# A change to a kernel

A Trainium2 kernel in raw Bass. Each change is traced through the code before it is run; then its result is given, and at the end why.

## The inputs

From the reference program:

~~~python
kernel_name = 'mk_xattn_ffn_d1_seqx_r4_aa7a8a'
~~~

The reference program's inputs, by name, type and shape:

~~~text
x: float32 [4, 512, 512]
ctx_2048: float32 [4, 512, 512]
L0_xattn_ln_w: float32 [512]
L0_xattn_ln_b: float32 [512]
L0_xattn_wq: float32 [2048, 512]
L0_xattn_wq_scale: float32 []
L0_xattn_q_in_scale: float32 [512]
L0_xattn_wqx: float32 [2048, 512]
L0_xattn_wqx_scale: float32 []
L0_xattn_qx_in_scale: float32 [512]
L0_xattn_wk: float32 [1024, 512]
L0_xattn_wk_scale: float32 []
L0_xattn_k_in_scale: float32 [512]
L0_xattn_wv: float32 [1024, 512]
L0_xattn_wv_scale: float32 []
L0_xattn_v_in_scale: float32 [512]
L0_xattn_w_kv_x: float32 [2048, 512]
L0_xattn_qln_w: float32 [128]
L0_xattn_qln_b: float32 [128]
L0_xattn_kln_w: float32 [128]
L0_xattn_kln_b: float32 [128]
L0_xattn_qxln_w: float32 [128]
L0_xattn_qxln_b: float32 [128]
L0_xattn_kxln_w: float32 [128]
L0_xattn_kxln_b: float32 [128]
L0_xattn_wproj: float32 [512, 4096]
L0_xattn_proj_w_scale: float32 []
L0_xattn_proj_in_scale: float32 []
L0_xattn_proj_smooth: float32 [4096]
L0_ffn_wq_gate: int32 [1408, 512]
L0_ffn_s_gate: float32 [1408]
L0_ffn_wq_up: int32 [1408, 512]
L0_ffn_s_up: float32 [1408]
L0_ffn_wq_down: int32 [512, 1408]
L0_ffn_s_down: float32 [512]
~~~

## The kernel

This version passes the check below. Parts that the changes do not touch are left out, as marked.

~~~python
from contextlib import ExitStack
import numpy as np
import concourse.bass as bass
from concourse import mybir
F32 = mybir.dt.float32
BF16 = mybir.dt.bfloat16
I16 = mybir.dt.int16
I32 = mybir.dt.int32
ALU = mybir.AluOpType
ACT = mybir.ActivationFunctionType
AX_X = mybir.AxisListType.X
P = 128
B, T, DM = 4, 512, 512
NTOK = B * T
G, D = 8, 128
HPG = 2
NH = G * HPG
CH = DM // P
TT = T // P
HID = 1408
HC = HID // P
SETS = 4
GW = 8 * D
HEADS = 2 * HPG
UNITS = HEADS * TT
TILES = 2 * TT
EPS = 1e-5
FP8_MAX = 448.0
EXPONENT = 0x7F80
MIN_BINADE = 2.0 ** -6
KEEP4 = 24.0
FREE = 1
W_FREE = 2
Z_FREE = 2 * 2
COLS = {}
# ... lines 36 to 39 left out
NCOLS = sum(n for _, n in COLS.values())
def block_kernel(nc, x, ctx_t, w_group, w_proj, w_gate, w_up, w_down, cols, s_down, out):
    x_tiles = x.rearrange("(b t p) d -> b p t d", b=B, p=P)
# ... lines 43 to 45 left out
    heads_dram = nc.dram_tensor("quantised_heads", (B, G, P, HEADS * T), BF16, kind="Internal").ap()
    stack = ExitStack()
    with stack:
        def sb(name, shape, dt):
            return stack.enter_context(nc.sbuf_tensor(name, shape, dt))
        def psum(name):
            return stack.enter_context(nc.psum_tensor(name, [P, 512], F32))
        def sem(name):
            return stack.enter_context(nc.semaphore(name))
# ... lines 55 to 62 left out
        pscale = sb("pscale", [P, 1], F32)
# ... lines 64 to 78 left out
            def __init__(self, region):
                self.region, self.at = region, 0
            def __call__(self, shape, dt):
                n = int(np.prod(shape)) * (2 if dt in (F32, I32) else 1)
                v = self.region[:, self.at:self.at + n]
                self.at += n
                if dt != BF16:
                    v = v.bitcast(dt)
                if len(shape) == 1:
                    return v
                names = "abcde"[:len(shape)]
                return v.rearrange(f"p ({' '.join(names)}) -> p {' '.join(names)}",
                                   **{k: s for k, s in zip(names[1:], shape[1:])})
        def c_(name, i=0, n=1):
            at = COLS[name][0] + i
            return col[:, at:at + n]
        carve = Carve(wide)
        xq = carve([SETS, CH, NTOK], BF16)
        ctx_hi = carve([CH, NTOK], BF16)
        ctx_lo = carve([CH, NTOK], BF16)
        PART, PAR = CH * GW, 2 * CH * GW
        w_bf = carve([2 * PAR], BF16)
        carve = Carve(wide)
        wp = carve([G * HEADS, DM], BF16)
        wgu = carve([CH, 2 * HID], BF16)
        wd = carve([HC, DM], BF16)
        stage = carve([2, 4096], F32)
        h_hi = carve([HC, T], BF16)
        h_lo = carve([HC, T], BF16)
        zt_hi = carve([CH, T], BF16)
        zt_lo = carve([CH, T], BF16)
        carve = Carve(stage.rearrange("p a b -> p (a b)").bitcast(BF16))
        silu = carve([2, T], F32)
        hid = carve([2, T], F32)
        scaled = carve([2, DM], F32)
        carve = Carve(local)
        x_in = carve([2, TT, DM], F32)
        z1 = carve([TT, DM], F32)
        z2 = carve([TT, DM], F32)
        y4 = carve([2, SETS * T], BF16)
        mag4 = carve([SETS * T], BF16)
        sum4 = carve([SETS * T], BF16)
        ctx_raw = carve([NTOK], F32)
# ... lines 122 to 124 left out
        carve = Carve(local)
# ... lines 126 to 129 left out
        pt_hi = carve([2, TT, T], BF16)
        pt_lo = carve([2, TT, T], BF16)
        heads = carve([HEADS, T], BF16)
        y = carve([2, T], BF16)
        mag = carve([T], BF16)
        summed = carve([T], BF16)
        sq = carve([3 * D], F32)
        qn = carve([2, 3 * D], F32)
        qk_full = carve([3 * D], F32)
        p_exp = carve([2, T], F32)
        p_norm = carve([2, T], F32)
        carve = Carve(local)
        heads_in = carve([G, HEADS, T], BF16)
        x1 = carve([2 * TT * DM], F32)
        x_res = carve([TT, DM], F32)
        z3 = carve([TT, DM], F32)
        y_out = carve([2, DM], F32)
        sdown = carve([DM], F32)
        ps_s = [psum(f"ps_s{i}") for i in range(2)]
        ps_pt = [psum(f"ps_pt{i}") for i in range(2)]
        ps_pj = [psum(f"ps_pj{i}") for i in range(2)]
        ps_qt = psum("ps_qt")
        ps_o = psum("ps_o")
        ps_up = [ps_qt, ps_o]
        def raw(c):
            return w_raw[:, bass.ds((c % 2) * GW, GW)]
        waited_act = sem("waited_act")
        waited_dve = sem("waited_dve")
        cols_in = sem("cols_in")
        ident_zero = sem("ident_zero")
        ones_set = sem("ones_set")
        const_ready = sem("const_ready")
        scales_ready = sem("scales_ready")
        x_loaded = sem("x_loaded")
        ctx_loaded = sem("ctx_loaded")
        ctx_hi_done = sem("ctx_hi_done")
        ctx_lo_done = sem("ctx_lo_done")
# ... lines 167 to 187 left out
        qn_done = sem("qn_done")
        qt_done = sem("qt_done")
        full_done = sem("full_done")
# ... lines 191 to 202 left out
        heads_stored = sem("heads_stored")
        stage_loaded = [sem(f"stage_loaded{i}") for i in range(2)]
        stage_done = sem("stage_done")
        sdown_in = sem("sdown_in")
        heads_back = sem("heads_back")
        x_back = sem("x_back")
        pj_done = sem("pj_done")
# ... lines 210 to 213 left out
        gate_done = sem("gate_done")
        up_done = sem("up_done")
        silu_done = sem("silu_done")
        hid_done = sem("hid_done")
        hhi_done = sem("hhi_done")
        hlo_done = sem("hlo_done")
        down_done = sem("down_done")
        scaled_done = sem("scaled_done")
        out_ready = sem("out_ready")
        out_stored = [sem(f"out_stored{i}") for i in range(2)]
        LN_STEPS = 2 * TT
        QUANT_STEPS = 4
        N_STAGE, PROJ_PIECES, GATE_UP_PIECES = 10, 4, 4
        SLOTS = B * UNITS
        GROUP_TILES = B * TILES
        GROUP_HEADS = B * HEADS
        MAX_LAG, EXP_LAG, SUM_LAG, NORM_LAG = 1, 1, 2, 2
        TURN_LAG, HI_LAG, LO_LAG = 3, 4, 4
        PV_LAG, Y_LAG, QUANT_LAG, STORE_LAG = 6, 9, 10, 11
        SQ_LAG, VAR_LAG, QN_LAG = 1, 1, 2
        QT_LAG, QK_LAG, REST_LAG = 5, 6, 6
        PREP_FIRST, PREP_STEP = 4, 10
        SUMS_LAG, CENTRE_LAG, SCALE_LAG, W_HI_LAG, W_LO_LAG = 2, 2, 3, 4, 5
        TAIL = 4 + STORE_LAG
        STAGE_SLOTS = [SLOTS - UNITS + 2 + 3 * n for n in range(PROJ_PIECES)]
        CONVERT_LAG = 6
        def slots(last):
            return range(SLOTS + (TAIL if last else 0))
        def unit_at(slot, lag, first):
            u = slot - lag
            return [u] if u < SLOTS and (u >= 0 or not first) else []
        def head_at(slot, lag, first):
            u = slot - lag - (TT - 1)
            return [u // TT] if u % TT == 0 and u < SLOTS and (u >= 0 or not first) else []
        def tile_at(slot, lag, first, last):
            k, odd = divmod(slot - lag - 1, 2)
            n = GROUP_TILES - TILES if last else GROUP_TILES
            return [k] if not odd and k < n and (k >= 0 or not first) else []
        def prep_at(slot, lag, last):
            return [c for c in range(CH) if PREP_FIRST + PREP_STEP * c + lag == slot and not last]
        def tile_place(k):
            return (k // TILES + 1) % 2, k % TILES
        def stage_pieces(wp_d, wg_d, wu_d, wd_d):
            pieces = []
            wp_v = wp_d.rearrange("(f p) n -> p f n", p=P)
            for i in range(4):
                pieces.append((wp_v[:, 8 * i:8 * i + 8], wp[:, 8 * i:8 * i + 8], 0.0))
            for k, src in enumerate((wg_d, wu_d)):
                v = src.rearrange("(c p) n -> p c n", p=P)
                for i in range(2):
                    pieces.append((v[:, 2 * i:2 * i + 2], wgu[:, 2 * i:2 * i + 2, k * HID:(k + 1) * HID], -128.0))
            v = wd_d.rearrange("(c p) n -> p c n", p=P)
            pieces.append((v[:, 0:6], wd[:, 0:6], -128.0))
            pieces.append((v[:, 6:HC], wd[:, 6:HC], -128.0))
            return pieces
        block = stack.enter_context(nc.Block())
        @block.sync
        def _(sp):
            for first in (x_loaded, w_loaded, heads_stored, *out_stored):
                sp.sem_inc(first, 16 * FREE)
            sp.dma_start(col[:], cols).then_inc(cols_in, 16)
            def load_x(b):
                sp.wait_ge(x_loaded, 16 * (b + FREE))
                sp.wait_ge(ln_z, 2 * b - 3 + Z_FREE)
                x_dst = local[:, bass.ds((b % 2) * (2 * TT * DM), 2 * TT * DM)].bitcast(F32)
                sp.dma_start(x_dst.rearrange("p (t d) -> p t d", t=TT),
                             x_tiles[bass.ds(b, 1)].rearrange("o p t d -> (o p) t d")).then_inc(x_loaded, 16)
            def load_chunks(b):
                sp.wait_ge(w_loaded, 16 * (b + FREE))
                sp.wait_ge(w_ready, b - 1 + W_FREE)
                sp.dma_start(raw(b), wg_chunks[0, bass.ds(b, 1)].rearrange("o p n -> (o p) n")).then_inc(w_loaded, 16)
                sp.wait_ge(ctx_lo_done, b + FREE)
                sp.dma_start(ctx_raw[:], ctx_chunks[bass.ds(b, 1)].rearrange("o p t -> (o p) t")).then_inc(ctx_loaded, 16)
            load_x(0)
# ... lines 288 to 291 left out
            def stage_load(n):
                src, dst, _ = pieces[n]
                if n >= 2:
                    sp.wait_ge(stage_done, n - 1)
                rows, width = src.shape[1], src.shape[2]
                view = stage[:, n % 2, 0:rows * width].bitcast(src.dtype)
                sp.dma_start(view.rearrange("p (r w) -> p r w", w=width), src).then_inc(stage_loaded[n % 2], 16)
            pieces = stage_pieces(w_proj, w_gate, w_up, w_down)
            def group(g, first, last):
                for slot in slots(last):
                    for c in prep_at(slot, -PREP_FIRST, last):
                        sp.wait_ge(w_loaded, 16 * (CH * g + CH + c + FREE))
                        sp.wait_ge(w_ready, CH * g + CH + c - 1 + W_FREE)
                        src = wg_chunks[bass.ds(g + 1, 1), c].rearrange("o p n -> (o p) n")
                        sp.dma_start(raw(c), src).then_inc(w_loaded, 16)
                    for H in head_at(slot, STORE_LAG, first):
                        if H % HEADS == HEADS - 1:
                            sp.wait_ge(heads_done, GROUP_HEADS * g + H + 1)
                            dst = heads_dram[H // HEADS % B, bass.ds(g + H // GROUP_HEADS, 1)]
                            sp.dma_start(dst.rearrange("o p n -> (o p) n"), heads.rearrange("p h t -> p (h t)"))\
                                .then_inc(heads_stored, 16)
                    if last and slot in STAGE_SLOTS:
                        if slot == STAGE_SLOTS[0]:
                            sp.wait_ge(proj_done, GROUP_TILES * G)
                        stage_load(STAGE_SLOTS.index(slot))
            group(0, True, False)
            with sp.Fori(1, G - 1) as g:
                group(g, False, False)
            group(G - 1, False, True)
            sp.wait_ge(heads_done, B * HEADS * G)
            sp.dma_start(sdown[:], s_down).then_inc(sdown_in, 16)
            sp.wait_ge(heads_stored, 16 * (B * G + FREE))
            sp.dma_start(heads_in.rearrange("p g h t -> p g (h t)"),
                         heads_dram[0].rearrange("g p n -> p g n")).then_inc(heads_back, 16)
            sp.dma_start(x_res[:], x_tiles[0]).then_inc(x_back, 16)
            for n in range(PROJ_PIECES, N_STAGE):
                stage_load(n)
            def store(b, tt):
                sp.wait_ge(out_ready, TT * b + tt + 1)
                dst = out_tiles[b, tt] if isinstance(b, int) else out_tiles[bass.ds(b, 1), tt].rearrange("o p d -> (o p) d")
                sp.dma_start(dst, y_out[:, tt % 2]).then_inc(out_stored[tt % 2], 16)
            with sp.Fori(1, B) as b:
                sp.wait_ge(pj_done, TT * b)
                sp.dma_start(heads_in.rearrange("p g h t -> p g (h t)"),
                             heads_dram[bass.ds(b, 1)].rearrange("o g p n -> p (o g) n")).then_inc(heads_back, 16)
                sp.wait_ge(x1_done, TT * b)
                sp.dma_start(x_res[:], x_tiles[bass.ds(b, 1)].rearrange("o p t d -> (o p) t d")).then_inc(x_back, 16)
                for tt in range(TT):
                    store(b - 1, tt)
            for tt in range(TT):
                store(B - 1, tt)
            for stored in out_stored:
                sp.wait_ge(stored, 16 * (B * TT // 2 + FREE))
        @block.tensor
        def _(pe):
            mm, tr = nc.tensor.matmul, nc.tensor.transpose
            pe.wait_ge(const_ready, 1)
            with pe.Fori(0, B) as b:
                pe.wait_ge(ln_z, 2 * b + 2 + Z_FREE)
                for c in range(CH):
# ... lines 352 to 355 left out
                    last.then_inc(zt_done, 1)
            def w_at(par, part, c, at, n):
                start = part * PART + c * GW + at
                return w_bf[:, bass.ds(par * PAR, PAR)][:, start:start + n]
            def project(b, i, half, par, t):
                c0 = i % TT
                tok = slice(b * T + c0 * P, b * T + (c0 + 1) * P)
                dst = ps_pj[i % 2]
                if half == 0 and not (isinstance(t, int) and t < 2):
                    pe.wait_ge(qn_done, t - 1)
                cross = i >= TT
                jobs = []
                if not cross:
                    jobs.append((0, 256, [(xq[:, 0, c, tok], c, part) for c in range(CH) for part in range(2)]))
                    jobs.append((256, 128, [(xq[:, 2, c, tok], c, part) for c in range(CH) for part in range(2)]))
                    jobs.append((384, 128, [(xq[:, 3, c, tok], c, part) for c in range(CH) for part in range(2)]))
                else:
                    jobs.append((0, 256, [(xq[:, 1, c, tok], c, part) for c in range(CH) for part in range(2)]))
                    jobs.append((256, 256, [(ctx_hi[:, c, tok], c, part) for c in range(CH) for part in range(2)] +
                                           [(ctx_lo[:, c, tok], c, 0) for c in range(CH)]))
                for at, n, terms in (jobs[:1] if half == 0 else jobs[1:]):
                    for k, (lhs, c, part) in enumerate(terms):
                        last = mm(dst[:, at:at + n], lhs, w_at(par, part, c, cross * 512 + at, n),
                                  start=(k == 0), stop=(k == len(terms) - 1))
                if half == 1:
                    last.then_inc(proj_done, 1)
            def turn_qk(i, t):
                pe.wait_ge(qn_done, t + 1)
                pe.wait_ge(full_done, t)
                for h in range(3):
                    last = tr(ps_qt[:, h * D:(h + 1) * D], qn[:, i % 2, h * D:(h + 1) * D], ident[:])
                last.then_inc(qt_done, 1)
            pe.wait_ge(w_ready, CH + W_FREE)
            pe.wait_ge(xq_done, B * CH)
            pe.wait_ge(ctx_lo_done, CH + FREE)
            for i in range(TILES):
                for half in range(2):
                    project(0, i, half, 0, i)
                if i >= 1:
                    turn_qk(i - 1, i - 1)
            turn_qk(TILES - 1, TILES - 1)
            def group(g, first, last):
                for slot in slots(last):
                    for u in unit_at(slot, PV_LAG + TT - 1, first):
                        H, tc = u // TT, u % TT
                        b, head = H // HEADS, H % HEADS
                        cross = head // HPG
                        if tc == 0:
                            pe.wait_ge(ptlo_done, SLOTS * g + TT * (H + 1))
                            pe.wait_ge(y_done, GROUP_HEADS * g + H + FREE)
                        vh, vl = v_hi[:, b % 2, cross, tc], v_lo[:, b % 2, cross, tc]
                        ph, pl = pt_hi[:, H % 2, tc], pt_lo[:, H % 2, tc]
                        mm(ps_o[:], vh, ph, start=(tc == 0), stop=False)
                        mm(ps_o[:], vh, pl, start=False, stop=False)
                        last_mm = mm(ps_o[:], vl, ph, start=False, stop=(tc == TT - 1))
                        if tc == TT - 1:
                            last_mm.then_inc(pv_done, 1)
                    for k in tile_at(slot, QT_LAG, first, last):
                        turn_qk(tile_place(k)[1], GROUP_TILES * g + TILES + k)
                    k, half = slot // 2, slot % 2
                    if k < (GROUP_TILES - TILES if last else GROUP_TILES):
                        b, i = k // TILES, k % TILES
                        if k == GROUP_TILES - TILES and half == 0:
                            pe.wait_ge(w_ready, CH * g + 2 * CH + W_FREE)
                        project((b + 1) % B, i, half, (g + 1) % 2 if b == B - 1 else g % 2, GROUP_TILES * g + TILES + k)
                    for u in unit_at(slot, 0, first):
                        b, head, qt = u // UNITS, u // TT % HEADS, u % TT
                        cross, hh = head // HPG, head % HPG
                        if u % (UNITS // 2) == 0:
                            pe.wait_ge(qklo_done, TILES * (B * g + b) + TT * (1 + cross))
                        if not first or u >= 2:
                            pe.wait_ge(exp_done, SLOTS * g + u - 1)
                        qs = slice(qt * P, (qt + 1) * P)
                        q_h, q_l = qk_hi[:, b % 2, cross, hh, qs], qk_lo[:, b % 2, cross, hh, qs]
                        k_h, k_l = qk_hi[:, b % 2, cross, 2], qk_lo[:, b % 2, cross, 2]
                        mm(ps_s[u % 2][:], q_h, k_h, start=True, stop=False)
                        mm(ps_s[u % 2][:], q_h, k_l, start=False, stop=False)
                        mm(ps_s[u % 2][:], q_l, k_h, start=False, stop=True).then_inc(s_done, 1)
                    for u in unit_at(slot, TURN_LAG, first):
                        pe.wait_ge(norm_done, SLOTS * g + u + 1)
                        if not first or u >= 2:
                            pe.wait_ge(ptlo_done, SLOTS * g + u - 1)
                        for tc in range(TT):
                            last_tr = tr(ps_pt[u % 2][:, tc * P:(tc + 1) * P], p_norm[:, u % 2, tc * P:(tc + 1) * P],
                                         ident[:])
                        last_tr.then_inc(pt_done, 1)
            group(0, True, False)
            with pe.Fori(1, G - 1) as g:
                group(g, False, False)
            group(G - 1, False, True)
            def out_projection(b):
                pe.wait_ge(heads_back, 16 * (b + 1))
                for tt in range(TT):
                    if tt >= 2:
                        pe.wait_ge(x1_done, TT * b + tt - 1)
                    for f in range(G * HEADS):
                        last = mm(ps_s[tt % 2][:], heads_in[:, f // HEADS, f % HEADS, tt * P:(tt + 1) * P], wp[:, f],
                                  start=(f == 0), stop=(f == G * HEADS - 1))
                    last.then_inc(pj_done, 1)
            def turn_z(b):
                pe.wait_ge(ln_z, 2 * B + b + 1 + Z_FREE)
                for tt in range(TT):
                    if tt >= 2:
                        pe.wait_ge(ztlo_done, TT * b + tt - 1)
                    for c in range(CH):
                        last = tr(ps_pt[tt % 2][:, c * P:(c + 1) * P], z3[:, tt, c * P:(c + 1) * P], ident[:])
                    last.then_inc(z3t_done, 1)
            def gate_up(b):
                pe.wait_ge(ztlo_done, TT * (b + 1))
                for m in range(HC):
                    for k, bank, signal in ((0, ps_pj[m % 2], gate_done), (1, ps_up[m % 2], up_done)):
                        if m >= 2:
                            pe.wait_ge(hid_done, HC * b + m - 1)
                        for c in range(CH):
                            w = wgu[:, c, k * HID + m * P:k * HID + (m + 1) * P]
                            mm(bank[:], w, zt_hi[:, c], start=(c == 0), stop=False)
                            last = mm(bank[:], w, zt_lo[:, c], start=False, stop=(c == CH - 1))
                        last.then_inc(signal, 1)
            def down(b, overlapped):
                pe.wait_ge(hlo_done, HC * (b + 1))
                for tt in range(TT):
                    if tt >= 2:
                        pe.wait_ge(scaled_done, TT * b + tt - 1)
                    elif overlapped:
                        pe.wait_ge(x1_done, TT * (b + 1) + tt + 3)
                    for m in range(HC):
                        ts = slice(tt * P, (tt + 1) * P)
                        mm(ps_s[tt % 2][:], h_hi[:, m, ts], wd[:, m], start=(m == 0), stop=False)
                        last = mm(ps_s[tt % 2][:], h_lo[:, m, ts], wd[:, m], start=False, stop=(m == HC - 1))
                    last.then_inc(down_done, 1)
            pe.wait_ge(stage_done, PROJ_PIECES)
            out_projection(0)
            turn_z(0)
            pe.wait_ge(stage_done, N_STAGE)
            gate_up(0)
            with pe.Fori(1, B) as b:
                out_projection(b)
                down(b - 1, True)
                turn_z(b)
                gate_up(b)
            down(B - 1, False)
        @block.scalar
        def _(act):
            a = nc.scalar.activation
            act.sem_inc(y_done, FREE)
            def weight_hi(par, c, count):
                act.wait_ge(w_scaled, count)
                act.sem_inc(waited_act, 1)
                a(w_bf[:, bass.ds(par * PAR + c * GW, GW)], raw(c), ACT.Copy).then_inc(w_hi_done, 1)
# ... lines 505 to 522 left out
            def squares(i, t):
                act.wait_ge(proj_done, t + 1)
                act.wait_ge(red_done, t)
                a(sq[:], ps_pj[i % 2][:, 0:3 * D], ACT.Square).then_inc(sq_done, 1)
            def v_part(b, i, t):
                a(v_hi[:, b % 2, i // TT, i % TT], ps_pj[i % 2][:, 3 * D:4 * D], ACT.Copy).then_inc(vhi_done, 1)
            def qk_part(b, i, t):
                act.wait_ge(qt_done, t + 1)
                act.wait_ge(qklo_done, t)
                cross, ts = i // TT, slice((i % TT) * P, (i % TT + 1) * P)
                w, bias = qscaled[:, 2 * cross:2 * cross + 1], qscaled[:, 2 * cross + 1:2 * cross + 2]
                kw, kb = ("kxln_w", "kxln_b") if cross else ("kln_w", "kln_b")
                q_in, k_in = ps_qt[:, 0:2 * D], ps_qt[:, 2 * D:3 * D]
                a(qk_hi[:, b % 2, cross, 0:2, ts], q_in.rearrange("p (h t) -> p h t", h=2), ACT.Identity, bias=bias, scale=w)
                a(qk_hi[:, b % 2, cross, 2, ts], k_in, ACT.Identity, bias=c_(kb), scale=c_(kw))
                a(qk_full[:, 0:2 * D], q_in, ACT.Identity, bias=bias, scale=w)
                a(qk_full[:, 2 * D:3 * D], k_in, ACT.Identity, bias=c_(kb), scale=c_(kw)).then_inc(full_done, 1)
            act.wait_ge(xq_done, B * CH)
            for i in range(TILES):
# ... lines 542 to 546 left out
            def convert(n):
                src, dst, offset = stage_pieces(w_proj, w_gate, w_up, w_down)[n]
                act.wait_ge(stage_loaded[n % 2], 16 * (n // 2 + 1))
                rows, width = src.shape[1], src.shape[2]
                raw = stage[:, n % 2, 0:rows * width].bitcast(src.dtype).rearrange("p (r w) -> p r w", w=width)
                a(dst, raw, ACT.Copy, bias=offset).then_inc(stage_done, 1)
            def group(g, first, last):
                for slot in slots(last):
                    for k in tile_at(slot, SQ_LAG, first, last):
                        b, i = tile_place(k)
                        t = GROUP_TILES * g + TILES + k
                        squares(i, t)
                        v_part(b, i, t)
                    for u in unit_at(slot, HI_LAG, first):
                        H, qt = u // TT, u % TT
                        act.wait_ge(pt_done, SLOTS * g + u + 1)
                        if qt == 0 and (not first or H >= 2):
                            act.wait_ge(pv_done, GROUP_HEADS * g + H - 1)
                        a(pt_hi[:, H % 2, :, qt * P:(qt + 1) * P], ps_pt[u % 2].rearrange("p (c t) -> p c t", c=TT),
                          ACT.Copy).then_inc(pthi_done, 1)
                    for k in tile_at(slot, QK_LAG, first, last):
                        qk_part(*tile_place(k), GROUP_TILES * g + TILES + k)
                    for H in head_at(slot, Y_LAG, first):
                        act.wait_ge(pv_done, GROUP_HEADS * g + H + 1)
                        if not first or H >= 2:
                            act.wait_ge(heads_done, GROUP_HEADS * g + H - 1)
                        act.sem_inc(waited_act, 1)
                        column = HEADS * (g + H // GROUP_HEADS) + H % HEADS
                        a(y[:, H % 2], ps_o[:], ACT.Copy, scale=rsmooth[:, bass.ds(column, 1)]).then_inc(y_done, 1)
                    for c in prep_at(slot, W_HI_LAG, last):
                        weight_hi((g + 1) % 2, c, CH * g + CH + c + 1)
                    for u in unit_at(slot, EXP_LAG, first):
                        act.wait_ge(max_done, SLOTS * g + u + 1)
                        if not first or u >= 2:
                            act.wait_ge(norm_done, SLOTS * g + u - 1)
                        a(p_exp[:, u % 2], ps_s[u % 2][:], ACT.Exp, bias=neg_max[:, u % 4:u % 4 + 1],
                          accum_out=p_sum[:, u % 4:u % 4 + 1]).then_inc(exp_done, 1)
                    if last and slot - CONVERT_LAG in STAGE_SLOTS:
                        convert(STAGE_SLOTS.index(slot - CONVERT_LAG))
# ... lines 586 to 591 left out
            def finish(b):
# ... lines 593 to 596 left out
                def h_part(m):
                    act.wait_ge(hid_done, HC * b + m + 1)
                    a(h_hi[:, m], hid[:, m % 2], ACT.Copy).then_inc(hhi_done, 1)
                for m in range(HC):
                    act.wait_ge(gate_done, HC * b + m + 1)
                    if m >= 2:
                        act.wait_ge(hid_done, HC * b + m - 1)
                    a(silu[:, m % 2], ps_pj[m % 2][:], ACT.Silu, scale=c_("s_gate", m)).then_inc(silu_done, 1)
                    if m >= 1:
                        h_part(m - 1)
# ... lines 607 to 610 left out
        def _(pool):
# ... lines 612 to 617 left out
            def spread_cols(v):
                return v.unsqueeze(2).to_broadcast([P, 8, D])
            def by_head(c):
                return raw(c).rearrange("p (k d) -> p k d", k=8)
            def weight_centre(c, count):
                pool.wait_ge(w_step, 2 * count)
                tt_(by_head(c), by_head(c), spread_cols(w_mean[:]), ALU.subtract).then_inc(w_centred, 1)
            def weight_scale(c, count):
                pool.wait_ge(w_centred, count)
                tt_(by_head(c), by_head(c), spread_cols(wscale[:, bass.ds(8 * c, 8)]), ALU.mult).then_inc(w_scaled, 1)
            def power(n):
                pool.wait_ge(ln_var, n + 1)
                tt_(rstd[:], spread[:], minus_half[:, 0:TT], ALU.pow).then_inc(ln_rstd, 1)
# ... lines 631 to 634 left out
            def prepare_weights(b):
                weight_centre(b, b + 1)
                weight_scale(b, b + 1)
            def rests(b):
                pool.wait_ge(w_hi_done, b + 1)
                tt_(w_bf[:, bass.ds(b * GW + PART, GW)], raw(b), w_bf[:, bass.ds(b * GW, GW)], ALU.subtract)\
                    .then_inc(w_ready, 1)
                pool.wait_ge(ctx_hi_done, b + 1)
                tt_(ctx_lo[:, bass.ds(b, 1)].rearrange("p o t -> p (o t)"), ctx_raw[:],
                    ctx_hi[:, bass.ds(b, 1)].rearrange("p o t -> p (o t)"), ALU.subtract).then_inc(ctx_lo_done, 1)
# ... lines 645 to 651 left out
            def head_power(i, t):
                pool.wait_ge(var_done, t + 1)
                tt_(head_rstd[:, i % 2, 0:3], head_var[:, i % 2, 0:3], minus_half[:, 0:3], ALU.pow).then_inc(rstd_done, 1)
            def qk_rest(b, i, t):
                pool.wait_ge(full_done, t + 1)
                cross, ts = i // TT, slice((i % TT) * P, (i % TT + 1) * P)
                tt_(qk_lo[:, b % 2, cross, :, ts], qk_full[:].rearrange("p (h t) -> p h t", h=3),
                    qk_hi[:, b % 2, cross, :, ts], ALU.subtract).then_inc(qklo_done, 1)
# ... lines 660 to 664 left out
            def group(g, first, last):
                for slot in slots(last):
                    for c in prep_at(slot, CENTRE_LAG, last):
                        weight_centre(c, CH * g + CH + c + 1)
                    for c in prep_at(slot, SCALE_LAG, last):
                        weight_scale(c, CH * g + CH + c + 1)
                    for k in tile_at(slot, VAR_LAG, first, last):
                        head_power(tile_place(k)[1], GROUP_TILES * g + TILES + k)
                    for u in unit_at(slot, NORM_LAG, first):
                        pool.wait_ge(rsum_done, SLOTS * g + u + 1)
                        if not first or u >= 2:
                            pool.wait_ge(pt_done, SLOTS * g + u - 1)
                        tt_(p_norm[:, u % 2], p_exp[:, u % 2], r_sum[:, u % 4:u % 4 + 1].to_broadcast([P, T]), ALU.mult)\
                            .then_inc(norm_done, 1)
                    for k in tile_at(slot, REST_LAG, first, last):
                        qk_rest(*tile_place(k), GROUP_TILES * g + TILES + k)
# ... lines 681 to 684 left out
            with pool.Fori(0, B) as b:
                power(2 * B + b)
                for m in range(HC):
                    pool.wait_ge(hhi_done, HC * b + m + 1)
                    tt_(h_lo[:, m], hid[:, m % 2], h_hi[:, m], ALU.subtract).then_inc(hlo_done, 1)
        @block.vector
        def _(dve):
# ... lines 692 to 716 left out
            def weight_sums(c, count):
                dve.wait_ge(w_loaded, 16 * (count + FREE))
                v.tensor_reduce(w_sum[:], raw(c).rearrange("p (k d) -> p k d", k=8), AX_X, ALU.add).then_inc(w_step, 1)
                dve.wait_ge(w_step, 2 * count - 1)
                v.tensor_tensor(w_mean[:], w_sum[:], centre[:], ALU.mult).then_inc(w_step, 1)
            def weight_lo(par, c, count):
                dve.wait_ge(w_hi_done, count)
                hi = w_bf[:, bass.ds(par * PAR + c * GW, GW)]
                lo = w_bf[:, bass.ds(par * PAR + c * GW + PART, GW)]
                v.tensor_tensor(lo, raw(c), hi, ALU.subtract).then_inc(w_ready, 1)
            def ln_stats(src):
                for tt in range(TT):
                    v.bn_stats(stats[:, tt], src(tt)).then_inc(ln_step, 1)
            def ln_variance(n):
                dve.wait_ge(ln_step, LN_STEPS * n + TT)
                dve.sem_inc(waited_dve, 1)
                for tt in range(TT):
                    v.bn_aggr(moments[:, tt], stats[:, tt]).then_inc(ln_step, 1)
                dve.wait_ge(ln_step, LN_STEPS * (n + 1))
                v.tensor_scalar(spread[:], moments[:, :, 1], EPS, None, ALU.add).then_inc(ln_var, 1)
            def ln_apply(n, src, dst):
                dve.wait_ge(ln_rstd, n + 1)
                for tt in range(TT):
                    last = v.tensor_scalar(dst[:, tt], src(tt), moments[:, tt, 0:1], rstd[:, tt:tt + 1],
                                           ALU.subtract, ALU.mult)
                last.then_inc(ln_z, 1)
            def layer_norm(n, src, dst):
                ln_stats(src)
                ln_variance(n)
                ln_apply(n, src, dst)
            def quantise(n, dst, val, magnitude, total, signal, free=None):
                at = QUANT_STEPS * n
                v.tensor_scalar(val, val, FP8_MAX, -FP8_MAX, ALU.min, ALU.max).then_inc(quant_step, 1)
                dve.wait_ge(quant_step, at + 1)
                v.tensor_scalar(magnitude.bitcast(I16), val.bitcast(I16), EXPONENT, None, ALU.bitwise_and)\
                    .then_inc(quant_step, 1)
                dve.wait_ge(quant_step, at + 2)
                v.tensor_scalar(magnitude, magnitude, MIN_BINADE, KEEP4, ALU.max, ALU.mult).then_inc(quant_step, 1)
                dve.wait_ge(quant_step, at + 3)
                v.tensor_tensor(total, val, magnitude, ALU.add).then_inc(quant_step, 1)
                dve.wait_ge(quant_step, at + 4)
                if free:
                    free()
# ... lines 760 to 764 left out
            def x_at(b):
                xb = local[:, bass.ds((b % 2) * (2 * TT * DM), 2 * TT * DM)].bitcast(F32)
                return lambda tt: xb[:, tt * DM:(tt + 1) * DM]
            def z1_at(tt):
                return z1[:, tt]
            def quantise_chunk(b, c):
                dve.wait_ge(y4_done, CH * b + c + 1)
                quantise(CH * b + c, xq[:, :, c, bass.ds(b * T, T)], y4[:, c % 2], mag4, sum4, xq_done)
            dve.wait_ge(x_loaded, 16 * (1 + FREE))
            layer_norm(0, x_at(0), z1)
            dve.wait_ge(ln_z, 1 + Z_FREE)
            layer_norm(1, z1_at, z2)
            with dve.Fori(0, B - 1) as b:
                weight_sums(b, b + 1)
                n = 2 * b + 2
                dve.wait_ge(x_loaded, 16 * (b + 2 + FREE))
                dve.sem_inc(waited_dve, 1)
                ln_stats(x_at(b + 1))
# ... lines 783 to 797 left out
            def head_variance(i, t):
                dve.wait_ge(sq_done, t + 1)
                v.tensor_reduce(sq_sum[:, i % 2, 0:3], sq[:].rearrange("p (h d) -> p h d", h=3), AX_X, ALU.add)\
                    .then_inc(red_done, 1)
                dve.wait_ge(red_done, t + 1)
                v.tensor_scalar(head_var[:, i % 2, 0:3], sq_sum[:, i % 2, 0:3], 1.0 / D, EPS, ALU.mult, ALU.add)\
                    .then_inc(var_done, 1)
            def v_rest(b, i, t):
                dve.wait_ge(vhi_done, t + 1)
                v.tensor_tensor(v_lo[:, b % 2, i // TT, i % TT], ps_pj[i % 2][:, 3 * D:4 * D],
                                v_hi[:, b % 2, i // TT, i % TT], ALU.subtract).then_inc(vlo_done, 1)
            def head_norm(i, t):
                dve.wait_ge(rstd_done, t + 1)
                if not isinstance(t, int) or t >= 2:
                    dve.wait_ge(qt_done, t - 1)
                v.tensor_tensor(qn[:, i % 2].rearrange("p (h d) -> p h d", h=3),
                                ps_pj[i % 2][:, 0:3 * D].rearrange("p (h d) -> p h d", h=3),
                                head_rstd[:, i % 2, 0:3].unsqueeze(2).to_broadcast([P, 3, D]), ALU.mult)\
                    .then_inc(qn_done, 1)
            for i in range(TILES):
                head_variance(i, i)
                v_rest(0, i, i)
                head_norm(i, i)
            def group(g, first, last):
                for slot in slots(last):
                    for c in prep_at(slot, SUMS_LAG, last):
                        weight_sums(c, CH * g + CH + c + 1)
                    for u in unit_at(slot, MAX_LAG, first):
                        dve.wait_ge(s_done, SLOTS * g + u + 1)
                        v.tensor_reduce(neg_max[:, u % 4:u % 4 + 1], ps_s[u % 2][:], AX_X, ALU.max, negate=True)\
                            .then_inc(max_done, 1)
                    for H in head_at(slot, QUANT_LAG, first):
                        head = H % HEADS
                        dve.wait_ge(y_done, GROUP_HEADS * g + H + 1 + FREE)
                        def stored():
                            if head == 0:
                                dve.wait_ge(heads_stored, 16 * (B * g + H // HEADS + FREE))
                        quantise(B * CH + GROUP_HEADS * g + H, heads[:, head], y[:, H % 2], mag, summed, heads_done, stored)
                    for u in unit_at(slot, SUM_LAG, first):
                        dve.wait_ge(exp_done, SLOTS * g + u + 1)
                        v.reciprocal(r_sum[:, u % 4:u % 4 + 1], p_sum[:, u % 4:u % 4 + 1]).then_inc(rsum_done, 1)
                    for c in prep_at(slot, W_LO_LAG, last):
                        weight_lo((g + 1) % 2, c, CH * g + CH + c + 1)
                    for k in tile_at(slot, QN_LAG, first, last):
                        head_norm(tile_place(k)[1], GROUP_TILES * g + TILES + k)
                    for k in tile_at(slot, VAR_LAG, first, last):
                        head_variance(tile_place(k)[1], GROUP_TILES * g + TILES + k)
                    for u in unit_at(slot, LO_LAG, first):
                        H, qt = u // TT, u % TT
                        dve.wait_ge(pthi_done, SLOTS * g + u + 1)
                        dst = slice(qt * P, (qt + 1) * P)
                        v.tensor_tensor(pt_lo[:, H % 2, :, dst], ps_pt[u % 2].rearrange("p (c t) -> p c t", c=TT),
                                        pt_hi[:, H % 2, :, dst], ALU.subtract).then_inc(ptlo_done, 1)
                    for k in tile_at(slot, VAR_LAG, first, last):
                        v_rest(*tile_place(k), GROUP_TILES * g + TILES + k)
            group(0, True, False)
            with dve.Fori(1, G - 1) as g:
                group(g, False, False)
            group(G - 1, False, True)
            def x1_at(b, tt):
                if isinstance(b, int):
                    at = (b % 2) * TT * DM + tt * DM
                    return x1[:, at:at + DM]
                return x1[:, bass.ds((b % 2) * (TT * DM) + tt * DM, DM)]
            def residual(b):
                dve.wait_ge(x_back, 16 * (b + 1))
                for tt in range(TT):
                    dve.wait_ge(pj_done, TT * b + tt + 1)
                    v.scalar_tensor_tensor(x1_at(b, tt), ps_s[tt % 2][:], pscale[:, 0:1], x_res[:, tt], ALU.mult, ALU.add)\
                        .then_inc(x1_done, 1)
                dve.wait_ge(x1_done, TT * (b + 1))
                dve.sem_inc(waited_dve, 1)
                layer_norm(2 * B + b, lambda tt: x1_at(b, tt), z3)
            def output(b):
                for tt in range(TT):
                    dve.wait_ge(down_done, TT * b + tt + 1)
                    v.tensor_tensor(scaled[:, tt % 2], ps_s[tt % 2][:], sdown[:], ALU.mult).then_inc(scaled_done, 1)
                    dve.wait_ge(scaled_done, TT * b + tt + 1)
                    dve.wait_ge(out_stored[tt % 2], 16 * (TT // 2 * b + tt // 2 + FREE))
                    v.tensor_tensor(y_out[:, tt % 2], scaled[:, tt % 2], x1_at(b, tt), ALU.add).then_inc(out_ready, 1)
            def hidden(b):
                for tt in range(TT):
                    dve.wait_ge(zthi_done, TT * b + tt + 1)
                    dst = slice(tt * P, (tt + 1) * P)
                    v.tensor_tensor(zt_lo[:, :, dst], ps_pt[tt % 2].rearrange("p (c t) -> p c t", c=CH), zt_hi[:, :, dst],
                                    ALU.subtract).then_inc(ztlo_done, 1)
                for m in range(HC):
                    dve.wait_ge(silu_done, HC * b + m + 1)
                    dve.wait_ge(up_done, HC * b + m + 1)
                    if m >= 2:
                        dve.wait_ge(hlo_done, HC * b + m - 1)
                    v.scalar_tensor_tensor(hid[:, m % 2], ps_up[m % 2][:], c_("s_up", m), silu[:, m % 2],
                                           ALU.mult, ALU.mult).then_inc(hid_done, 1)
            dve.wait_ge(sdown_in, 16)
            residual(0)
            hidden(0)
            with dve.Fori(1, B) as b:
                residual(b)
                output(b - 1)
                hidden(b)
            output(B - 1)
def kernel(**inputs):
    import concourse.bacc as bacc
    from concourse.bass_utils import run_bass_kernel_spmd
    a = {k: np.asarray(v) for k, v in inputs.items()}
    xa = {k[len("L0_xattn_"):]: v for k, v in a.items() if k.startswith("L0_xattn_")}
    ff = {k[len("L0_ffn_"):]: v for k, v in a.items() if k.startswith("L0_ffn_")}
    def per_group(w, n):
        return w.reshape(G, n, DM).transpose(0, 2, 1)
    kvx = xa["w_kv_x"]
    w_group = np.concatenate([per_group(xa["wq"], 256), per_group(xa["wk"], 128), per_group(xa["wv"], 128),
                              per_group(xa["wqx"], 256), per_group(kvx[:G * D], 128), per_group(kvx[G * D:], 128)], axis=2)
    order = [f for g in range(G) for f in (2 * g, 2 * g + 1, NH + 2 * g, NH + 2 * g + 1)]
    w_proj = xa["wproj"].T.reshape(2 * NH, D, DM)[order].reshape(2 * NH * D, DM)
    smooth = xa["proj_smooth"].reshape(2 * NH, D)[order]
    def column(v):
        return np.broadcast_to(v.reshape(1, 1), (P, 1))
    def chunked(v):
        return v.reshape(-1, P).T
# ... lines 917 to 937 left out
    args = [nc.dram_tensor(n, v.shape, mybir.dt.from_np(v.dtype), kind="ExternalInput").ap() for n, v in arrays.items()]
    out = nc.dram_tensor("out", (NTOK, DM), F32, kind="ExternalOutput").ap()
# ... lines 940 to 943 left out
~~~

## The check

Each version is built for the chip and then run in the instruction-level simulator with its race detector on. The run must end, and the outputs must be finite and agree with the reference within bounds. A version can fail by a data race, a semaphore race, a deadlock, NaN or inf, wrong values, a read of memory that it has not written, or a refusal by the build. The simulator fills memory that was never written with NaN and refuses most reads of bytes that still belong to an earlier tile.

## Change 1, to the kernel above

~~~diff
--- before.py
+++ after.py
@@ -102,11 +102,9 @@
         wp = carve([G * HEADS, DM], BF16)
         wgu = carve([CH, 2 * HID], BF16)
         wd = carve([HC, DM], BF16)
-        stage = carve([2, 4096], F32)
-        h_hi = carve([HC, T], BF16)
-        h_lo = carve([HC, T], BF16)
-        zt_hi = carve([CH, T], BF16)
-        zt_lo = carve([CH, T], BF16)
+        heads_in = carve([G, HEADS, T], BF16)
+        x_res = carve([TT, DM], F32)
+        stage = carve([2, 2 * HID], F32)
         carve = Carve(stage.rearrange("p a b -> p (a b)").bitcast(BF16))
         silu = carve([2, T], F32)
         hid = carve([2, T], F32)
@@ -139,18 +137,21 @@
         p_exp = carve([2, T], F32)
         p_norm = carve([2, T], F32)
         carve = Carve(local)
-        heads_in = carve([G, HEADS, T], BF16)
         x1 = carve([2 * TT * DM], F32)
-        x_res = carve([TT, DM], F32)
         z3 = carve([TT, DM], F32)
         y_out = carve([2, DM], F32)
         sdown = carve([DM], F32)
+        h_hi = carve([HC, T], BF16)
+        h_lo = carve([HC, T], BF16)
+        zt_hi = carve([CH, T], BF16)
+        zt_lo = carve([CH, T], BF16)
         ps_s = [psum(f"ps_s{i}") for i in range(2)]
         ps_pt = [psum(f"ps_pt{i}") for i in range(2)]
         ps_pj = [psum(f"ps_pj{i}") for i in range(2)]
         ps_qt = psum("ps_qt")
         ps_o = psum("ps_o")
         ps_up = [ps_qt, ps_o]
+        EARLY_BANKS = [*ps_pj, ps_qt]
         def raw(c):
             return w_raw[:, bass.ds((c % 2) * GW, GW)]
         waited_act = sem("waited_act")
@@ -223,7 +224,9 @@
         out_stored = [sem(f"out_stored{i}") for i in range(2)]
         LN_STEPS = 2 * TT
         QUANT_STEPS = 4
-        N_STAGE, PROJ_PIECES, GATE_UP_PIECES = 10, 4, 4
+        ROWS = 2 * HID // DM
+        PROJ_PIECES = -(-G * HEADS // ROWS)
+        N_STAGE = PROJ_PIECES + 2 * CH // 2 + -(-HC // ROWS)
         SLOTS = B * UNITS
         GROUP_TILES = B * TILES
         GROUP_HEADS = B * HEADS
@@ -235,8 +238,11 @@
         PREP_FIRST, PREP_STEP = 4, 10
         SUMS_LAG, CENTRE_LAG, SCALE_LAG, W_HI_LAG, W_LO_LAG = 2, 2, 3, 4, 5
         TAIL = 4 + STORE_LAG
-        STAGE_SLOTS = [SLOTS - UNITS + 2 + 3 * n for n in range(PROJ_PIECES)]
-        CONVERT_LAG = 6
+        STAGE_SLOTS = [SLOTS - UNITS + 2 + 2 * n for n in range(PROJ_PIECES)]
+        CONVERT_LAG = 2
+        HEADS_SLOT = STAGE_SLOTS[1]
+        EARLY_TILES, EARLY_FIRST = 3, SLOTS + 3
+        EARLY_STEP = -(-EARLY_TILES * G * HEADS // (SLOTS + TAIL - EARLY_FIRST))
         def slots(last):
             return range(SLOTS + (TAIL if last else 0))
         def unit_at(slot, lag, first):
@@ -255,16 +261,18 @@
             return (k // TILES + 1) % 2, k % TILES
         def stage_pieces(wp_d, wg_d, wu_d, wd_d):
             pieces = []
-            wp_v = wp_d.rearrange("(f p) n -> p f n", p=P)
-            for i in range(4):
-                pieces.append((wp_v[:, 8 * i:8 * i + 8], wp[:, 8 * i:8 * i + 8], 0.0))
+            v = wp_d.rearrange("(f p) n -> p f n", p=P)
+            for r in range(0, G * HEADS, ROWS):
+                rows = slice(r, min(r + ROWS, G * HEADS))
+                pieces.append((v[:, rows], wp[:, rows], 0.0))
             for k, src in enumerate((wg_d, wu_d)):
                 v = src.rearrange("(c p) n -> p c n", p=P)
-                for i in range(2):
-                    pieces.append((v[:, 2 * i:2 * i + 2], wgu[:, 2 * i:2 * i + 2, k * HID:(k + 1) * HID], -128.0))
+                for i in range(0, CH, 2):
+                    pieces.append((v[:, i:i + 2], wgu[:, i:i + 2, k * HID:(k + 1) * HID], -128.0))
             v = wd_d.rearrange("(c p) n -> p c n", p=P)
-            pieces.append((v[:, 0:6], wd[:, 0:6], -128.0))
-            pieces.append((v[:, 6:HC], wd[:, 6:HC], -128.0))
+            for r in range(0, HC, ROWS):
+                rows = slice(r, min(r + ROWS, HC))
+                pieces.append((v[:, rows], wd[:, rows], -128.0))
             return pieces
         block = stack.enter_context(nc.Block())
         @block.sync
@@ -314,22 +322,24 @@
                         if slot == STAGE_SLOTS[0]:
                             sp.wait_ge(proj_done, GROUP_TILES * G)
                         stage_load(STAGE_SLOTS.index(slot))
+                    if last and slot == HEADS_SLOT:
+                        sp.wait_ge(heads_stored, 16 * (B * (G - 1) + 1 + FREE))
+                        sp.dma_start(heads_in.rearrange("p g h t -> p g (h t)"),
+                                     heads_dram[0].rearrange("g p n -> p g n")).then_inc(heads_back, 16)
+                        sp.dma_start(x_res[:], x_tiles[0]).then_inc(x_back, 16)
             group(0, True, False)
             with sp.Fori(1, G - 1) as g:
                 group(g, False, False)
             group(G - 1, False, True)
             sp.wait_ge(heads_done, B * HEADS * G)
             sp.dma_start(sdown[:], s_down).then_inc(sdown_in, 16)
-            sp.wait_ge(heads_stored, 16 * (B * G + FREE))
-            sp.dma_start(heads_in.rearrange("p g h t -> p g (h t)"),
-                         heads_dram[0].rearrange("g p n -> p g n")).then_inc(heads_back, 16)
-            sp.dma_start(x_res[:], x_tiles[0]).then_inc(x_back, 16)
             for n in range(PROJ_PIECES, N_STAGE):
                 stage_load(n)
             def store(b, tt):
                 sp.wait_ge(out_ready, TT * b + tt + 1)
                 dst = out_tiles[b, tt] if isinstance(b, int) else out_tiles[bass.ds(b, 1), tt].rearrange("o p d -> (o p) d")
                 sp.dma_start(dst, y_out[:, tt % 2]).then_inc(out_stored[tt % 2], 16)
+            sp.wait_ge(heads_stored, 16 * (B * G + FREE))
             with sp.Fori(1, B) as b:
                 sp.wait_ge(pj_done, TT * b)
                 sp.dma_start(heads_in.rearrange("p g h t -> p g (h t)"),
@@ -379,6 +389,11 @@
                                   start=(k == 0), stop=(k == len(terms) - 1))
                 if half == 1:
                     last.then_inc(proj_done, 1)
+            def out_matmul(bank, tt, f):
+                last = mm(bank[:], heads_in[:, f // HEADS, f % HEADS, tt * P:(tt + 1) * P], wp[:, f],
+                          start=(f == 0), stop=(f == G * HEADS - 1))
+                if f == G * HEADS - 1:
+                    last.then_inc(pj_done, 1)
             def turn_qk(i, t):
                 pe.wait_ge(qn_done, t + 1)
                 pe.wait_ge(full_done, t)
@@ -418,6 +433,15 @@
                         if k == GROUP_TILES - TILES and half == 0:
                             pe.wait_ge(w_ready, CH * g + 2 * CH + W_FREE)
                         project((b + 1) % B, i, half, (g + 1) % 2 if b == B - 1 else g % 2, GROUP_TILES * g + TILES + k)
+                    if last and slot >= EARLY_FIRST:
+                        if slot == EARLY_FIRST:
+                            pe.wait_ge(stage_done, PROJ_PIECES)
+                            pe.wait_ge(heads_back, 16)
+                            pe.wait_ge(full_done, GROUP_TILES * G)
+                            pe.wait_ge(qn_done, GROUP_TILES * G)
+                        at = EARLY_STEP * (slot - EARLY_FIRST)
+                        for n in range(at, min(at + EARLY_STEP, EARLY_TILES * G * HEADS)):
+                            out_matmul(EARLY_BANKS[n // (G * HEADS)], n // (G * HEADS), n % (G * HEADS))
                     for u in unit_at(slot, 0, first):
                         b, head, qt = u // UNITS, u // TT % HEADS, u % TT
                         cross, hh = head // HPG, head % HPG
@@ -449,9 +473,7 @@
                     if tt >= 2:
                         pe.wait_ge(x1_done, TT * b + tt - 1)
                     for f in range(G * HEADS):
-                        last = mm(ps_s[tt % 2][:], heads_in[:, f // HEADS, f % HEADS, tt * P:(tt + 1) * P], wp[:, f],
-                                  start=(f == 0), stop=(f == G * HEADS - 1))
-                    last.then_inc(pj_done, 1)
+                        out_matmul(ps_s[tt % 2], tt, f)
             def turn_z(b):
                 pe.wait_ge(ln_z, 2 * B + b + 1 + Z_FREE)
                 for tt in range(TT):
@@ -483,8 +505,9 @@
                         mm(ps_s[tt % 2][:], h_hi[:, m, ts], wd[:, m], start=(m == 0), stop=False)
                         last = mm(ps_s[tt % 2][:], h_lo[:, m, ts], wd[:, m], start=False, stop=(m == HC - 1))
                     last.then_inc(down_done, 1)
-            pe.wait_ge(stage_done, PROJ_PIECES)
-            out_projection(0)
+            for tt in range(EARLY_TILES, TT):
+                for f in range(G * HEADS):
+                    out_matmul(ps_s[tt % 2], tt, f)
             turn_z(0)
             pe.wait_ge(stage_done, N_STAGE)
             gate_up(0)
@@ -859,16 +882,17 @@
                     at = (b % 2) * TT * DM + tt * DM
                     return x1[:, at:at + DM]
                 return x1[:, bass.ds((b % 2) * (TT * DM) + tt * DM, DM)]
-            def residual(b):
+            def residual(b, banks):
                 dve.wait_ge(x_back, 16 * (b + 1))
                 for tt in range(TT):
                     dve.wait_ge(pj_done, TT * b + tt + 1)
-                    v.scalar_tensor_tensor(x1_at(b, tt), ps_s[tt % 2][:], pscale[:, 0:1], x_res[:, tt], ALU.mult, ALU.add)\
+                    v.scalar_tensor_tensor(x1_at(b, tt), banks[tt][:], pscale[:, 0:1], x_res[:, tt], ALU.mult, ALU.add)\
                         .then_inc(x1_done, 1)
                 dve.wait_ge(x1_done, TT * (b + 1))
                 dve.sem_inc(waited_dve, 1)
                 layer_norm(2 * B + b, lambda tt: x1_at(b, tt), z3)
             def output(b):
+                dve.wait_ge(sdown_in, 16)
                 for tt in range(TT):
                     dve.wait_ge(down_done, TT * b + tt + 1)
                     v.tensor_tensor(scaled[:, tt % 2], ps_s[tt % 2][:], sdown[:], ALU.mult).then_inc(scaled_done, 1)
@@ -888,11 +912,10 @@
                         dve.wait_ge(hlo_done, HC * b + m - 1)
                     v.scalar_tensor_tensor(hid[:, m % 2], ps_up[m % 2][:], c_("s_up", m), silu[:, m % 2],
                                            ALU.mult, ALU.mult).then_inc(hid_done, 1)
-            dve.wait_ge(sdown_in, 16)
-            residual(0)
+            residual(0, [*EARLY_BANKS, ps_s[EARLY_TILES % 2]])
             hidden(0)
             with dve.Fori(1, B) as b:
-                residual(b)
+                residual(b, ps_s * 2)
                 output(b - 1)
                 hidden(b)
             output(B - 1)
~~~

### Trace

1. The diff, in order.
 - Carve of `wide`: `heads_in` and `x_res` move in, `stage` shrinks to [2, 2816] F32, and `h_hi`, `h_lo`, `zt_hi`, `zt_lo` leave.
 - Carve of `local`: `heads_in` and `x_res` leave; the four h/zt buffers go to the end.
 - New `EARLY_BANKS` = ps_pj[0], ps_pj[1], ps_qt.
 - `ROWS`, `PROJ_PIECES`, `N_STAGE`, `STAGE_SLOTS`, `CONVERT_LAG`, `HEADS_SLOT` and the EARLY constants; pieces recut.
 - sync: loads of `heads_in` and `x_res` move to `HEADS_SLOT`; the full `heads_stored` wait moves below the stage loads.
 - tensor: `out_matmul`, early matmuls in the last group, and a tail for tile 3.
 - vector: `residual` takes banks; the `sdown_in` wait moves into `output`.

2. Space in `wide`, in bf16 elements. wp 16384, wgu to 27648, wd to 33280, heads_in to 49664, x_res to 53760, stage to 65024. The old sum was also 65024, and the first carve reaches 65536. Space is enough.

3. Space in `local`. x1 0–8192, z3 to 12288, y_out to 14336, sdown to 15360, h_hi to 20992, h_lo to 26624, zt_hi to 28672, zt_lo to 30720. The old carve reached 35840, so it fits.

4. Stage arithmetic. ROWS = 2816//512 = 5, PROJ_PIECES = 7, N_STAGE = 7+4+3 = 14. The pieces are 7 for wp (last one 2 rows), 4 for gate/up and 3 for down (5, 5, 1), so 14. The largest uses 2816 elements of a half, exactly its size. Loads are at slots 50, 52, …, 62 and converts at 52, …, 64; there are 79 slots.

5. Can the stage loads deadlock? Load n=2 at slot 54 waits `stage_done` 1, given by ACT at slot 52. Load 6 at slot 62 waits 5, from ACT slot 60. The store at slot 58 follows load 3, which waits 2, from ACT slot 54. DVE needs that store at slot 61. No cycle forms.

6. Does the `heads_in` load overwrite live data? It covers 33280–49664, over ctx_hi, ctx_lo and the start of w_bf; x_res and stage lie over w_bf. SP waits `proj_done` ≥ GROUP_TILES*G = 256 at slot 50. The last projection is k=23, t=224+8+23=255, so 256 covers every PE read. PE had waited `w_ready` and `ctx_lo_done`, so the writers are ordered too.

7. Is the `heads_stored` threshold at slot 52 sound? It is 16*(28+1+1) = 480. Stores in the last group come at slots 26, 42, 58 and 74, so store 30 is already issued. Could its increments meet the wait in place of store 29's? At H=4 `stored()` makes DVE wait 16*(28+1+1) = 480 before writing heads, and SP waits `heads_done` for H=7 before store 30. So 480 precedes store 30's issue. The load reads heads_dram[0], while stores 30–32 write rows 1–3. Closed.

8. Early matmuls. EARLY_FIRST = 67, EARLY_STEP = 96/12 = 8, slots 67–78, n = 0..95. First trip: ps_pj[0], f 0–7. Middle: n=32 starts ps_pj[1] at slot 71. Last: n=88–95 in ps_qt. `pj_done` rises at n=31, 63, 95. The bank readers are squares, v_part, v_rest, head_norm and qk_part. `qn_done` ≥ 256 follows v_rest (DVE slot 48 against 49), which followed v_part; `full_done` ≥ 256 covers ps_qt. PV uses ps_o, another bank. `stage_done` 7 needs ACT slot 64, which needs PE only up to slot 64. `heads_back` 16 covers the operand.

9. Tile 3 goes to ps_s[1]. Its last reader is exp for u=63. PE waited `norm_done` for u=63 at slot 66, which follows `exp_done`. `residual(0, ...)` reads [ps_pj[0], ps_pj[1], ps_qt, ps_s[1]], the banks written. `gate_up(0)` rewrites the first three only after `ztlo_done` 4. Closed.

10. New overlays in `local`. The four carves in the left-out lines 126 to 129 are, by their indexing, qk_hi and qk_lo (6144 each) and v_hi and v_lo (2048 each), 16384 together; the following names then end at 35840, equal to the old third carve. So pt_hi is 16384–20480, pt_lo to 24576, heads 24576–26624, and y, mag, summed to 28672. x1, z3 and y_out lie over qk and v. DVE writes x1 after its last `y_done` wait, which follows `pv_done`, and after every `s_done`. `sdown` follows `heads_done` 128. zt_hi lies over y, mag and summed, whose users have ended on the way to `ln_z`.

11. Who still uses `heads` when h_lo is written? h_lo is 20992–26624, so h_lo[:, 7] to h_lo[:, 10] cover exactly 24576–26624. The last store, at SP slot 74, reads all of `heads` by DMA and signals `heads_stored` to 16*33 = 528. The writer is pool: `pool.wait_ge(hhi_done, HC * b + m + 1)` then `tt_(h_lo[:, m], ...)`, b=0, m=7.

12. Does anything put that DMA's end before the write? Backwards: hhi_done ← hid_done ← silu_done, up_done ← gate_up(0) ← ztlo_done 4 and stage_done 14 ← layer norm ← residual(0) ← pj_done, x_back. `heads_back` and `x_back` now come from slot 52, before the last store is issued. DVE's `stored()` runs only for head 0, at most 16*32. The only wait for 528 is `sp.wait_ge(heads_stored, 16 * (B * G + FREE))` after stage_load(13), and b=0 of pool depends on nothing SP issues after it. In the old code this wait stood before the loads of `heads_in` and `x_res`, and x_res held 24576–28672.

13. Might the stage loads, later on SP's queue, serve as the order? The Trainium skill's page on DMA bandwidth and descriptors says that within one queue of one engine a later descriptor's completion implies earlier reads ended, but completion is not FIFO per issuing engine and the order an author has is the completion semaphore. In time the write comes much later, but no awaited increment of the store covers it.

14. `output` waits `sdown_in` 16 before reading sdown; that is sound. The full `heads_stored` wait still precedes the loads for b=1..3. No deadlock or wrong count was found. The standing fault is the write-after-read between the last store of `heads` and pool's h_lo[:, 7..10]. Values would probably be right by timing, so a race report is the likely first failure; a detector crediting queue order would let it pass.

Verdict before the run: it fails with a data race (chance of passing: 23 in 100).

### Result

The version passed the check.

## Why change 1 passed

A near version deadlocked:

~~~text
DeadlockException: Deadlock detected!
simulate(): machine quiescent with 11 timeline(s) still parked — deadlock:
  Core 0: PE waits for ACT, ACT waits for PE.
  The program has branches, so an instruction said to be still to come may never run.
  Core 0: PE is stuck at I-6353 (EventSemaphore, just before kernel.py:393): stage_done (Sem150) is 5 and must be >= 7. ACT I-9951 (Activation, kernel.py:575) would add 1, but comes 6 instructions after I-9941, where ACT is stuck; 8 more instructions would add to it.
[cut]
~~~

From that version to this one:

~~~diff
--- before.py
+++ after.py
@@ -242,5 +242,5 @@
         CONVERT_LAG = 2
         HEADS_SLOT = STAGE_SLOTS[1]
-        EARLY_TILES, EARLY_FIRST = 3, SLOTS - 4
+        EARLY_TILES, EARLY_FIRST = 3, SLOTS + 3
         EARLY_STEP = -(-EARLY_TILES * G * HEADS // (SLOTS + TAIL - EARLY_FIRST))
         def slots(last):
~~~

The easiest place to break is the wait at the head of the early matmuls, `pe.wait_ge(stage_done, PROJ_PIECES)`, which needs 7. `EARLY_FIRST = SLOTS + 3` puts it at slot 67. The last score unit is issued at slot 63 and the last `TURN_LAG` transpose at slot 66, and ACT up to slot 64 needs PE only up to slot 64, so nothing ACT needs for the conversion at slot 64 lies behind the wait.

The near version used `SLOTS - 4`, slot 60. There the early block precedes that slot's scores and transpose. ACT had converted pieces 0 to 4, at slots 52 to 60, hence the value 5. In slot 61 it likely stood at `act.wait_ge(pt_done, SLOTS * g + u + 1)` for u=57, whose transpose follows the parked wait. Conversion 5 is due at slot 62. I-9951 plus 8 more instructions matches the remaining 9 of 14.

The last store of `heads` has finished reading it before `h_lo` overwrites it. Its read precedes the later stage loads on the same SP queue, and `stage_loaded`, `stage_done` and `gate_up` carry that order to Pool. The rule is the Trainium skill's DMA page: a later descriptor's completion implies that earlier ones in that queue of that engine have finished reading.

On a chip. No chip run of this version is shown, and a pass in the simulator leaves that open.

The trace in hindsight. Step 13 went wrong. It quoted the rule that "a later descriptor's completion implies earlier reads ended", then set it aside for "completion is not FIFO per issuing engine". That caution concerns writes landing and DMAs using fewer engines. Here only the store's read of `heads` matters. The store and stage loads 7 to 13 all span 128 partitions, so each likely uses all 16 engines. ACT waits the full count in `act.wait_ge(stage_loaded[n % 2], 16 * (n // 2 + 1))`, and `pe.wait_ge(stage_done, N_STAGE)` precedes `gate_up(0)`.

Step 12's statement that no wait for 528 reaches Pool is true, but its conclusion does not follow. Step 14 then ranked a closed hazard as the likely failure. Step 7 omits the store at slot 10, the previous group's last; its 480 remains right. Step 8 did close the deadlock risk that the near version shows, though without naming the slot-66 transpose.

To carry over. When a removed semaphore wait exposes a buffer that a DMA reads, check whether a later DMA on the same queue, using the same engines and fully waited for, already orders the overwrite. When a blocking wait enters a software-pipelined slot loop, check that the producer's path needs nothing issued behind it.
